# A change to a kernel

A Trainium2 kernel in raw Bass. Each change is traced through the code before it is run; then its result is given, and at the end why.

## The inputs

The reference program's inputs, by name, type and shape:

~~~text
x: float32 [8, 1024, 128]
adj: float32 [1024, 1024]
L0_gnn_W1: float32 [256, 128]
L0_gnn_b1: float32 [256]
L0_gnn_g1: float32 [256]
L0_gnn_be1: float32 [256]
L0_gnn_W2: float32 [128, 256]
L0_gnn_b2: float32 [128]
L0_gnn_g2: float32 [128]
L0_gnn_be2: float32 [128]
L1_gnn_W: float32 [128, 128]
L1_gnn_b_lin: float32 [128]
L1_gnn_b: float32 [128]
L2_gnn_W1: float32 [128, 128]
L2_gnn_b1: float32 [128]
L2_gnn_W2: float32 [128, 128]
L2_gnn_b2: float32 [128]
L3_gnn_W: float32 [128, 128]
L3_gnn_a: float32 [256, 1]
~~~

## The kernel

This version passes the check below. Parts that the changes do not touch are left out, as marked.

~~~python
from contextlib import ExitStack, contextmanager
import concourse.bass as bass
from concourse import mybir
ALU = mybir.AluOpType
ACT = mybir.ActivationFunctionType
F32 = mybir.dt.float32
BF16 = mybir.dt.bfloat16
AX_X = mybir.AxisListType.X
P = 128
N = 1024
NT = N // P
RETIRED = []
@contextmanager
def semaphore(nc, name):
# ... lines 15 to 21 left out
def load_adjacency(nc, S, adj, tag="0"):
    with semaphore(nc, "adj_loaded" + tag) as adj_loaded, nc.Block() as block:
# ... lines 24 to 29 left out
def build_constants(nc, S):
    with semaphore(nc, "filled") as filled, semaphore(nc, "selected") as selected, nc.Block() as block:
# ... lines 32 to 39 left out
            nc.gpsimd.tensor_copy(S["ident16"][:, :], S["ident"][:, :]).then_inc(filled, 1)
            pool.wait_ge(filled, 3)
def clear_reflectors(nc, S):
    with semaphore(nc, "v_cleared") as v_cleared, nc.Block() as block:
# ... lines 44 to 47 left out
def build_laplacian(nc, S, gcn=False):
    A, L, ident = S["adj"], S["L"], S["ident"]
    with ExitStack() as ctx:
        tag = "g" if gcn else "l"
        sem = lambda n: ctx.enter_context(semaphore(nc, tag + n))
        turned = [ctx.enter_context(nc.psum_tensor(f"{tag}lap_turned{k}", [P, 2, 512], F32)) for k in range(2)]
        drow = ctx.enter_context(nc.psum_tensor(tag + "lap_drow", [P, 2, 512], F32))
        st = ctx.enter_context(nc.sbuf_tensor(tag + "lap_stat", [P, 12, NT], F32))
        junk = ctx.enter_context(nc.sbuf_tensor(tag + "lap_junk", [P, N], F32))
        dg = ctx.enter_context(nc.sbuf_tensor(tag + "lap_diag", [P, NT, P], F32))
        rows, cols, diag, deg, root, rinv, tmp, half, pos, dd = (st[:, i, :] for i in range(10))
        tr_done, tr_copied, summed, deg_ready, root_ready, dg_ready, row_ready = map(
            sem, ("lap_tr_done", "lap_tr_copied", "lap_summed", "lap_deg_ready", "lap_root_ready", "lap_dg_ready", "lap_row_ready"))
        chain = sem("lap_chain")
# ... lines 62 to 73 left out
                last = nc.tensor.matmul(drow[:, t // 4, (t % 4) * P:(t % 4) * P + P], S["ones"][:, :], dg[:, t, :],
                                        start=True, stop=True)
# ... lines 76 to 84 left out
        def _(dve):
            n = [0]
            def link(ins):
                n[0] += 1
                ins.then_inc(chain, 1)
                dve.wait_ge(chain, n[0])
# ... lines 91 to 102 left out
            dve.wait_ge(root_ready, 1)
# ... lines 104 to 116 left out
            for t in range(NT):
# ... lines 118 to 122 left out
                link(nc.vector.scalar_tensor_tensor(out=L[:, t, :], in0=L[:, t, :], scalar=half[:, t:t + 1],
                                                    in1=drow[:, :, :].rearrange("p a c -> p (a c)"), op0=ALU.mult, op1=ALU.mult))
                if gcn:
                    continue
                link(nc.vector.scalar_tensor_tensor(out=L[:, t, t * P:(t + 1) * P], in0=ident[:, :], scalar=dd[:, t:t + 1],
                                                    in1=L[:, t, t * P:(t + 1) * P], op0=ALU.mult, op1=ALU.add))
# ... lines 129 to 134 stand in the diff
    with ExitStack() as ctx:
        sem = lambda n: ctx.enter_context(semaphore(nc, "tri_" + n))
# ... lines 137 to 146 stand in the diff
        eS = sb("eS", [P, NB_P]); tauS = sb("tauS", [P, NB_P]); dS = sb("dS", [P, NB_P]); dq = sb("dq", [P, NB_P]); kS = sb("kS", [P, NB_P]); DS = sb("DS", [P, N])
        low = sb("low", [P, P]); half = sb("half", [P, P])
        PTa, PTb = (S["Y"][:, k, :] for k in range(2))
        ybank = ps("y", [P, 512]); rbank = ps("r", [P, 512]); kbank = ps("k", [P, 512]); pbank = ps("p", [P, 512])
        ring = [ps(f"ring{k}", [P, 512]) for k in range(4)]
# ... lines 152 to 164 stand in the diff
        panel_done, saved, window_ready, turned, turned_copied, prod_ready, updated, start_ready, low_ready, last_ready = map(
            sem, ("panel_done", "saved", "window_ready", "turned", "turned_copied", "prod_ready", "updated", "start_ready", "low_ready", "last_ready"))
        block = ctx.enter_context(nc.Block())
        LP = P // NB_P
        bodies = [(0, 0, 1, 1, NB_P), (0, 1, LP - 1, 0, NB_P)] + [(b, 0, LP, 0, NB_P) for b in range(1, NT - 1)] \
# ... lines 170 to 175 stand in the diff
        per_chunks = [len(chunks(bd[0])) if k != last_body else 0 for k, bd in enumerate(bodies)]
        count = [bd[2] for bd in bodies]
        chunks_before = [sum(per_chunks[i] * count[i] for i in range(k)) for k in range(len(bodies))]
        panels_before = [sum(count[:k]) for k in range(len(bodies))]
        xcol = lambda b: A[:, b:NT, XC:XC + 1].rearrange("p t o -> p (t o)")
        vcol = lambda b, s: A[:, b:NT, N + s:N + s + 1].rearrange("p t o -> p (t o)")
        wcol = lambda b, s: A[:, b:NT, N + NB_P + s:N + 3 * NB_P + s + 1:2 * NB_P]
        v_w = lambda b: A[:, b:NT, N:N + 2 * NB_P].rearrange("p t (f s) -> p t f s", f=2)
        w_v = lambda t, s: A[:, t, N + NB_P:N + 3 * NB_P].rearrange("p (f s) -> p f s", f=2)[:, :, 0:s]
        @block.gpsimd
        def _(pool):
            nc.gpsimd.memset(low[:, :], 1.0).then_inc(low_ready, 1)
            nc.gpsimd.memset(Mw[:, :, :], 1.0).then_inc(low_ready, 1)
            nc.gpsimd.memset(half_M[:, :, :], 0.5).then_inc(low_ready, 1)
            nc.gpsimd.memset(Hw[:, :, :], 0.0).then_inc(low_ready, 1)
            nc.gpsimd.memset(half[:, :], 0.5).then_inc(low_ready, 1)
# ... lines 192 to 195 left out
            for k, (b, it0, cnt, s0, s1) in enumerate(bodies):
                T = NT - b
                with pool.Fori(0, cnt) as it:
                    pool.wait_ge(window_ready, it + (panels_before[k] + 1))
                    for s in range(s0, s1):
                        r = s - s0
                        col = BnS[:, s, 0:T] if s else Cw[:, b:NT, 0]
# ... lines 203 to 217 stand in the diff
        @block.tensor
        def _(pe):
            def four(out, lhsT, rhs, start=True, stop=True):
                for g in range(4):
                    last = nc.tensor.matmul(out[32 * g:32 * g + 32, :], lhsT, rhs, start=start, stop=stop)
                return last
            pe.wait_ge(low_ready, 7)
            for k, (b, it0, cnt, s0, s1) in enumerate(bodies):
                T = NT - b
                with pe.Fori(0, cnt) as it:
# ... lines 228 to 230 left out
                    for s in range(s0, s1):
                        r = s - s0
                        hot = Hw[:, s, 0:1].broadcast_to([P, 32])
                        def product(t):
# ... lines 235 to 238 left out
                            if t == T - 1:
                                last.then_inc(mv_ready, 1)
                        if r:
                            pe.wait_ge(x_ready, r)
                        four(pivot(s), hot, A[:, b, XC - 1:XC + 1]).then_inc(pivot_ready, 1)
                        first = T if T <= 2 else 1
                        if not few(T):
                            for t in range(first):
                                product(t)
# ... lines 248 to 253 stand in the diff
                            if r:
                                pe.wait_ge(w_ready, r)
                            four(rows(s), hot, w_v(b, s)).then_inc(rows_ready, 1)
                            for t in range(T):
                                last = four(coefs(s), A[:, b + t, XC:XC + 1].broadcast_to([P, 32]), w_v(b + t, s), start=(t == 0), stop=(t == T - 1))
# ... lines 259 to 264 stand in the diff
                            tm = t1 if s else tr[:, 0:NT * 32].rearrange("p (t m) -> p t m", m=32)[:, :, 0]
                            t0 = b if s else 0
                            for t in range(T):
                                last = four(kappa(s), gx[:, b + t:b + t + 1].broadcast_to([P, 32]), tm[:, t0 + t:t0 + t + 1], start=(t == 0), stop=(t == T - 1))
                            last.then_inc(kappa_ready, 1)
                            pe.wait_ge(zh_ready, r + 1)
# ... lines 271 to 283 stand in the diff
                        continue
                    pe.wait_ge(w_ready, s1 - s0)
                    for f in range(2):
                        for t in range(T):
                            last = nc.tensor.transpose(ring[2 * f + t // 4][:, (t % 4) * P:(t % 4) * P + P],
                                                       A[:, b + t, N + NB_P * f:N + NB_P * f + 4 * NB_P], ident[:, :])
# ... lines 290 to 298 left out
            pe.wait_ge(w_ready, S_)
            pe.wait_ge(x_ready, S_)
            four(rows(NB_P - 1), Hw[:, NB_P - 1, 0:1].broadcast_to([P, 32]), w_v(NT - 1, NB_P - 1)).then_inc(rows_ready, 1)
            pe.wait_ge(last_ready, 4)
            four(sigma, ones[:, 0:32], part[:, :]).then_inc(norm_ready, 1)
            for c in range(2):
                last = nc.tensor.matmul(ring[2 + c][:, :], ones[:, :], DS[:, c * 512:(c + 1) * 512], start=True, stop=True)
            last.then_inc(norm_ready, 1)
        @block.scalar
        def _(act):
            act.wait_ge(low_ready, 7)
            for k, (b, it0, cnt, s0, s1) in enumerate(bodies):
                T = NT - b
                with act.Fori(0, cnt) as it:
# ... lines 313 to 317 left out
                    nc.scalar.activation(Hw[:, :, 0], ident[:, bass.ds(r0, NB_P)], ACT.Copy)
                    nc.scalar.activation(hot2[:, :], ident[:, bass.ds(r0, NB_P)], ACT.Copy, scale=0.5)
                    nc.scalar.activation(Mw[:, :, 0], low[:, bass.ds(r0, NB_P)], ACT.Copy)
                    nc.scalar.activation(half_M[:, :, 0], low[:, bass.ds(r0, NB_P)], ACT.Copy, scale=0.5)
                    nc.scalar.activation(Cw[:, b:NT, :], A[:, b:NT, bass.ds(i0, NB_P)], ACT.Copy).then_inc(window_ready, 1)
                    for s in range(s0, s1):
# ... lines 324 to 336 stand in the diff
                    nc.scalar.activation(V[:, b:NT, bass.ds(j0, W)], A[:, b:NT, N + s0:N + s1], ACT.Copy).then_inc(saved, 1)
                    nc.scalar.activation(eB[:, bass.ds(j0, W)], eS[:, s0:s1], ACT.Copy, scale=2.0).then_inc(saved, 1)
                    nc.scalar.activation(hinv[:, bass.ds(j0, W)], tauS[:, s0:s1], ACT.Copy).then_inc(saved, 1)
                    nc.scalar.activation(DS[:, bass.ds(i0 + s0, W)], dS[:, s0:s1], ACT.Copy).then_inc(saved, 1)
# ... lines 341 to 347 left out
        def _(dve):
            V_ = nc.vector
            dve.wait_ge(low_ready, 7)
            V_.memset(tiny[:, :], 1e-30).then_inc(start_ready, 1)
            V_.memset(one_half[:, 0:1], 1.0).then_inc(start_ready, 1)
            V_.memset(one_half[:, 1:2], 0.5).then_inc(start_ready, 1)
# ... lines 354 to 362 left out
            for k, (b, it0, cnt, s0, s1) in enumerate(bodies):
                T = NT - b
                act_t = slice(b, NT)
                with dve.Fori(0, cnt) as it:
                    pn = it + panels_before[k]
                    links = 0
                    def mark(ins):
                        nonlocal links
                        links += 1
                        ins.then_inc(chain, 1)
                        return links
                    def after(m):
                        dve.wait_ge(chain, m)
                    dve.wait_ge(window_ready, pn + 1)
                    def norm(r):
                        if r:
                            dve.wait_ge(x_ready, r)
# ... lines 380 to 386 stand in the diff
                        c3 = lambda a: a[:, b * 2 * NB_P:b * 2 * NB_P + T * 2 * s].rearrange("p (t f s) -> p t f s", f=2, s=s)
                        spread = lambda a: a.rearrange("p (f s) -> p f s", f=2).unsqueeze(1).broadcast_to([P, T, 2, s])
# ... lines 389 to 521 stand in the diff
                    kk = mark(V_.tensor_tensor(eS[:, s0:s1], pair[:, s0:s1, 1], fl[:, s0:s1], ALU.mult))
                    mark(V_.tensor_tensor(dq[:, f0:s1], zS[:, f0:s1, 0], BnS[:, f0:s1, 0], ALU.subtract))
                    if s0 == 0:
                        mark(V_.tensor_tensor(dq[:, 0:1], zS[:, 0, 0:1], Cw[:, b, 0:1], ALU.subtract))
                    kd = mark(V_.tensor_tensor(tauS[:, s0:s1], pair[:, s0:s1, 1], s4[:, s0:s1, 0], ALU.mult))
                    if few(T):
                        kd = mark(V_.tensor_tensor(kS[:, s0:s1], kappas, s4[:, s0:s1, 1], ALU.mult))
                        kappas = kS[:, s0:s1]
                    after(kk)
                    kk = mark(V_.tensor_tensor(eS[:, s0:s1], pivots, eS[:, s0:s1], ALU.subtract))
                    after(kd)
                    V_.scalar_tensor_tensor(out=dS[:, s0:s1], in0=kappas, scalar=2.0, in1=dq[:, s0:s1], op0=ALU.mult, op1=ALU.subtract).then_inc(panel_done, 1)
# ... lines 534 to 536 left out
                    dve.wait_ge(x_ready, s1 - s0)
# ... lines 538 to 544 left out
                    for i, (m, c0, w) in enumerate(chunks(b)):
                        dve.wait_ge(prod_ready, it * per_chunks[k] + (chunks_before[k] + i + 1))
                        a = A[:, b + m, b * P + c0:b * P + c0 + w]
                        V_.tensor_tensor(a, a, ring[i % 4][:, 0:w], ALU.add).then_inc(updated, 1)
                    dve.wait_ge(saved, pn * 4 + 5)
            b = NT - 1
            L_ = NB_P - 1
            c3 = prodb[:, 0:2 * L_].rearrange("p (f s) -> p f s", f=2)
            dve.wait_ge(rows_ready, L_)
            dve.wait_ge(x_ready, L_)
            dve.wait_ge(w_ready, L_)
            dve.wait_ge(saved, 4 * sum(count) + 1)
            V_.tensor_tensor(c3, v_w(b)[:, 0, :, 0:L_], rows(L_).rearrange("p (f s) -> p f s", f=2), ALU.mult).then_inc(last_ready, 1)
            dve.wait_ge(last_ready, 1)
            V_.tensor_reduce(rowsum[:, b:NT], c3, mybir.AxisListType.XY, ALU.add).then_inc(last_ready, 1)
            dve.wait_ge(last_ready, 2)
            V_.tensor_tensor(DS[:, N - 1:N], Cw[:, b, NB_P - 1:NB_P], rowsum[:, b:NT], ALU.add).then_inc(last_ready, 1)
# ... lines 562 to 572 left out
D = 128
GR = NB * NT
def flat(ap):
    return ap.rearrange("p a c -> p (a c)")
def norm_relu(nc, S, tag):
    x, h = S["x"], S["h"]
    with ExitStack() as ctx:
        sem = lambda n: ctx.enter_context(semaphore(nc, f"ln{tag}_" + n))
        sb = lambda n, s: ctx.enter_context(nc.sbuf_tensor(f"ln{tag}_" + n, s, F32))
        tot = sb("tot", [P, GR]); mean = sb("mean", [P, GR]); ss = sb("ss", [P, GR]); var = sb("var", [P, GR])
        root = sb("root", [P, GR]); inv = sb("inv", [P, GR]); sq = sb("sq", [P, 2, NT, D])
        chain, centred, squared, summed, var_ready, root_ready = map(
            sem, ("chain", "centred", "squared", "summed", "var_ready", "root_ready"))
# ... lines 586 to 627 left out
def load_rows(nc, S, x):
    with semaphore(nc, "x_loaded") as x_loaded, nc.Block() as block:
# ... lines 630 to 634 left out
def store_rows(nc, S, out):
    with semaphore(nc, "out_stored") as out_stored, nc.Block() as block:
# ... lines 637 to 641 left out
def gcn_layer(nc, S, prm):
    x, h, aT = S["x"], S["h"], S["aT"]
    F2, CH, NC = 2, 512, 2 * NB
    with ExitStack() as ctx:
        sem = lambda n: ctx.enter_context(semaphore(nc, "gcn_" + n))
        sb = lambda n, s: ctx.enter_context(nc.sbuf_tensor("gcn_" + n, s, F32))
# ... lines 648 to 651 left out
        inv = sb("inv", [P, F2]); sc = sb("sc", [P, F2]); bi = sb("bi", [P, F2])
# ... lines 653 to 786 left out
def attention_layer(nc, S, prm, dot):
    x, h, adj, ident = S["x"], S["h"], S["adj"], S["ident"]
    tag = "dot_" if dot else "gat_"
    T = NT
    with ExitStack() as ctx:
        sem = lambda n: ctx.enter_context(semaphore(nc, tag + n))
        sb = lambda n, s: ctx.enter_context(nc.sbuf_tensor(tag + n, s, F32))
# ... lines 794 to 797 left out
        tiny = sb("tiny", [P, 1]); mx = sb("mx", [P, NT]); nm = sb("nm", [P, NT]); sm = sb("sm", [P, NT]); ri = sb("ri", [P, NT]); s1 = sb("s1", [P, NT]); s2 = sb("s2", [P, N])
# ... lines 799 to 825 left out
        def _(pe):
# ... lines 827 to 829 left out
            with pe.Fori(0, NB) as b:
# ... lines 831 to 849 left out
                def turn(t):
                    pe.wait_ge(ex_ready, b * T + (t + 1))
                    for k in range(2):
                        if t:
                            pe.wait_ge(p_copied, b * (2 * T) + (2 * t - 1 + k))
                        for u in range(4):
                            last = nc.tensor.transpose(psP[k][:, u * P:(u + 1) * P], pr[:, t % 2, (4 * k + u) * P:(4 * k + u + 1) * P], ident[:, :])
                        last.then_inc(p_turned, 1)
# ... lines 858 to 915 left out
        def _(dve):
# ... lines 917 to 921 left out
                V.tensor_scalar(rep[:, :], S["ones"][:, :], cols[:, 1:2], None, ALU.mult).then_inc(rep_ready, 1)
# ... lines 923 to 925 left out
            with dve.Fori(0, NB) as b:
# ... lines 927 to 939 left out
                def process(t):
# ... lines 941 to 950 left out
                    else:
# ... lines 952 to 956 left out
                        V.tensor_tensor_reduce(out=st, in0=m[:, :], in1=adj[:, t, :], scale=1.0, scalar=-3e38, op0=ALU.add, op1=ALU.max,
                                               accum_out=mx[:, t:t + 1]).then_inc(z_read, 1)
# ... lines 959 to 979 left out
        sb = lambda n, s: ctx.enter_context(nc.sbuf_tensor("spec_" + n, s, F32))
# ... lines 981 to 1055 left out
def turn_matrix(nc, S, src, dst, tag):
    with ExitStack() as ctx:
        pst = [ctx.enter_context(nc.psum_tensor(f"{tag}_ps{k}", [P, 2, 512], F32)) for k in range(4)]
        done = ctx.enter_context(semaphore(nc, tag + "_done"))
# ... lines 1060 to 1079 left out
def back_transform(nc, S):
    V_, U = S["V"], S["U"]
    with ExitStack() as ctx:
        sem = lambda n: ctx.enter_context(semaphore(nc, "bt_" + n))
        sb = lambda n, s: ctx.enter_context(nc.sbuf_tensor("bt_" + n, s, F32))
        root = sb("root", [P, N])
# ... lines 1086 to 1089 left out
        rooted, scaled, gram_done, tri_ready, chain, mm, cp, vt_done, vt_copied, c_done, c_copied, u_done, u_sub, sel = (sem(k) for k in names)
# ... lines 1091 to 1199 left out
def eigenvalues(nc, S):
# ... lines 1201 to 1211 left out
    with ExitStack() as ctx:
        sem = lambda n: ctx.enter_context(semaphore(nc, "ev_" + n))
        sb = lambda n, s, d=F32: ctx.enter_context(nc.sbuf_tensor("ev_" + n, s, d))
# ... lines 1215 to 1228 left out
        spread = [ctx.enter_context(nc.psum_tensor(f"ev_spread{k}", [P, 512], F32))[:, 0:ROWS * W] for k in range(4)]
# ... lines 1230 to 1301 left out
        def _(dve):
# ... lines 1303 to 1340 left out
            for q in range(NPASS):
# ... lines 1342 to 1351 left out
                with dve.Fori(0, NG // PACK) as it:
                    k = 0
                    def mark(ins):
                        nonlocal k
                        k += 1
                        ins.then_inc(chain, 1)
                        return k
                    def after(m):
                        dve.wait_ge(chain, m)
                    mark(V.tensor_copy(dG[:, :], dH[:, bass.ds(it * (PACK * GRP), PACK * GRP)]))
                    kk = mark(V.tensor_copy(ne2G[:, :], ne2H[:, bass.ds(it * (PACK * GRP), PACK * GRP)]))
                    ready = [kk, kk]
                    for y in range(PACK):
                        z = y % 2
                        for s in range(GRP):
# ... lines 1367 to 1372 left out
                            for c, h in enumerate(halves):
                                after(ku[c])
                                ins = V.scalar_tensor_tensor(out=seq[:, z, s + 2, h], in0=seq[:, z, s, h], scalar=ne2G[:, i:i + 1], in1=u[:, h],
# ... lines 1376 to 1382 left out
                        for c, h in enumerate(halves):
                            after(ready[c])
                            ins = V.tensor_reduce(mx[:, h], seq[:, z, GRP:GRP + 2, h].rearrange("p s w -> p w s"), AX_X, ALU.max, apply_absolute_value=True)
# ... lines 1386 to 1449 left out
        sb = lambda n, s, d=F32: ctx.enter_context(nc.sbuf_tensor("vec_" + n, s, d))
# ... lines 1451 to 1462 left out
        t1, t2, t3, t4 = (sb(f"t{k}", [P, NT, J]) for k in range(1, 5)); pF = sb("pF", [P, 2, 2, NT]); pB = sb("pB", [P, 2, 2, NT])
# ... lines 1464 to 1469 left out
        chain, tables, gamma_ready, abs_ready, right_ready, right_scaled, z_ready, norm_ready, root_ready, factor_ready, scaled = map(
            sem, ("chain", "tables", "gamma_ready", "abs_ready", "right_ready", "right_scaled", "z_ready", "norm_ready", "root_ready", "factor_ready", "scaled"))
# ... lines 1472 to 1499 left out
            def mark(ins):
                n[0] += 1
                ins.then_inc(chain, 1)
                return n[0]
            def after(m):
                dve.wait_ge(chain, m)
# ... lines 1506 to 1760 left out
        sb = lambda n, s, d=F32: ctx.enter_context(nc.sbuf_tensor(n, s, d))
        mat = lambda n, k=N: nc.sbuf_tensor(n, [P, NT, k], F32)
        S = {"ident": sb("ident", [P, P]), "ident16": sb("ident16", [P, P], BF16), "ones": sb("ones", [P, P]), "deg": sb("deg", [P, NT]),
             "x": sb("x", [P, GR, D])}
# ... lines 1765 to 1838 left out
~~~

## The check

Each version is built for the chip and then run in the instruction-level simulator with its race detector on. The run must end, and the outputs must be finite and agree with the reference within bounds. A version can fail by a data race, a semaphore race, a deadlock, NaN or inf, wrong values, a read of memory that it has not written, or a refusal by the build. The simulator fills memory that was never written with NaN and refuses most reads of bytes that still belong to an earlier tile.

## Change 1, to the kernel above

~~~diff
--- before.py
+++ after.py
@@ -129,6 +129,7 @@
 NB_P = 32
 PADC = 5 * NB_P + 16
 XC = N + 5 * NB_P + 1
+FILL = {6: 8, 5: 10, 4: 8, 3: 10, 2: 12, 1: 12}
 def tridiagonalise(nc, S):
     A, V, ident, ones = S["L"], S["V"], S["ident"], S["ones"]
     dB, eB, hinv = S["dB"], S["eB"], S["hinv"]
@@ -137,10 +138,11 @@
         sb = lambda n, s, d=F32: ctx.enter_context(nc.sbuf_tensor("tri_" + n, s, d))
         ps = lambda n, s: ctx.enter_context(nc.psum_tensor("tri_" + n, s, F32))
         xm = sb("xm", [P, NT]); vm = sb("vm", [P, NT]); x2 = sb("x2", [P, NT]); x3 = sb("x3", [P, NT])
-        gx = sb("gx", [P, NT]); fB = sb("fB", [P, NT]); hm = sb("hm", [P, NT]); Bc = sb("Bc", [P, NT]); vmc = sb("vmc", [P, NT]); zh = sb("zh", [P, NT])
+        gx = sb("gx", [P, NT]); fB = sb("fB", [P, NT]); nB = sb("nB", [P, NT]); Bc = sb("Bc", [P, NT]); sM = sb("sM", [P, NT])
+        Cf = sb("Cf", [P, NT]); vmc = sb("vmc", [P, NT]); zh = sb("zh", [P, NT]); q1 = sb("q1", [P, NT])
         rowsum = sb("rowsum", [P, NT]); corr = sb("corr", [P, NT]); t1 = sb("t1", [P, NT]); qa = sb("qa", [P, NT]); q = sb("q", [P, NT])
-        zS = sb("zS", [P, NB_P, NT]); BnS = sb("BnS", [P, NB_P, NT]); part = sb("part", [P, 1]); kp = sb("kp", [P, 1]); kpc = sb("kpc", [P, 1]); x4 = sb("x4", [P, NT]); flm = sb("flm", [P, 1]); mu = sb("mu", [P, 1]); tiny = sb("tiny", [P, 1])
-        sg = sb("sg", [P, 1]); rt = sb("rt", [P, 1]); sgn2 = sb("sgn2", [P, 1]); aa = sb("aa", [P, 2]); one_half = sb("one_half", [P, 2]); fl = sb("fl", [P, NB_P]); s4 = sb("s4", [P, NB_P, 2])
+        zS = sb("zS", [P, NB_P, NT]); BnS = sb("BnS", [P, NB_P, NT]); part = sb("part", [P, 1]); kp = sb("kp", [P, 1]); mu = sb("mu", [P, 1]); tiny = sb("tiny", [P, 1])
+        sg = sb("sg", [P, 1]); rt = sb("rt", [P, 1]); S2 = sb("S2", [P, 1]); sgn2 = sb("sgn2", [P, 1]); aa = sb("aa", [P, 2]); one_half = sb("one_half", [P, 2]); fl = sb("fl", [P, NB_P]); s4 = sb("s4", [P, NB_P, 2])
         pair = sb("pair", [P, NB_P, 2]); inv = sb("inv", [P, 2])
         prodb = sb("prodb", [P, NT * 2 * NB_P]); prodc = sb("prodc", [P, NT * 2 * NB_P]); tr = sb("tr", [P, NT * 32])
         Cw = sb("Cw", [P, NT, NB_P]); Hw = sb("Hw", [P, NB_P, NT]); Mw = sb("Mw", [P, NB_P, NT]); hot2 = sb("hot2", [P, NB_P]); half_M = sb("half_M", [P, NB_P, NT])
@@ -152,13 +154,14 @@
         y = ybank[:, 0:NT * 32]; rows = lambda s: rbank[:, 0:2 * s]; coefs = lambda s: ring[0][:, 0:2 * s]; sigma = ring[1][:, 0:1]; c_sum = ring[2][:, 0:1]
         pivot = lambda s: pbank[:, 2 * s:2 * s + 2]
         kappa = lambda s: kbank[:, s:s + 1]
-        names = ("x_ready", "norm_part", "norm_ready", "pivot_ready", "root_ready", "rows_ready", "coefs_ready", "mv_ready", "xm_ready", "inv_ready", "c4_ready",
-                 "vm_ready", "vmc_ready", "v_ready", "w_ready", "kappa_part", "corr_part", "gx_ready", "t_ready", "zh_ready", "kappa_ready", "z_ready", "c_ready",
-                 "fl_ready", "Bn_ready", "pool_step", "chain")
+        sigma_v = kbank[:, NB_P:NB_P + 1]
+        names = ("x_ready", "norm_part", "norm_ready", "pivot_ready", "root_ready", "rows_ready", "coefs_ready", "mv_ready", "xm_ready", "inv_ready", "s4_ready",
+                 "sM_ready", "vm_ready", "v_ready", "w_ready", "kappa_part", "kappa_ready", "z_ready", "c_ready", "Bn_ready", "pool_step", "chain",
+                 "fl_ready", "Cf_ready", "sum_ready", "gx_ready", "t_ready", "vmc_ready", "zh_ready", "norm_again")
         handles = tuple(sem(n) for n in names)
-        (x_ready, norm_part, norm_ready, pivot_ready, root_ready, rows_ready, coefs_ready, mv_ready, xm_ready, inv_ready, c4_ready,
-         vm_ready, vmc_ready, v_ready, w_ready, kappa_part, corr_part, gx_ready, t_ready, zh_ready, kappa_ready, z_ready, c_ready,
-         fl_ready, Bn_ready, pool_step, chain) = handles
+        (x_ready, norm_part, norm_ready, pivot_ready, root_ready, rows_ready, coefs_ready, mv_ready, xm_ready, inv_ready, s4_ready,
+         sM_ready, vm_ready, v_ready, w_ready, kappa_part, kappa_ready, z_ready, c_ready, Bn_ready, pool_step, chain,
+         fl_ready, Cf_ready, sum_ready, gx_ready, t_ready, vmc_ready, zh_ready, norm_again) = handles
         numbers = sorted(h.num for h in handles)
         starts = [i for i, v in enumerate(numbers) if i == 0 or numbers[i - 1] != v - 1]
         step_ranges = [range(numbers[i], numbers[j - 1] + 1) for i, j in zip(starts, starts[1:] + [len(numbers)])]
@@ -170,6 +173,7 @@
             + [(NT - 1, 0, LP - 1, 0, NB_P), (NT - 1, LP - 1, 1, 0, NB_P - 1)]
         last_body = len(bodies) - 1
         few = lambda T: T <= 4
+        idle = lambda T: FILL.get(T, 0)
         def chunks(b):
             T = NT - b
             return [(m, c0, min(512, T * P - c0)) for m in range(T) for c0 in range(0, T * P, 512)]
@@ -203,15 +207,19 @@
                         if r:
                             pool.wait_ge(x_ready, r)
                         nc.gpsimd.tensor_tensor(xm[:, b:NT], xcol(b), Mw[:, s, 0:T], ALU.mult).then_inc(xm_ready, 1)
-                        pool.wait_ge(fl_ready, r + 1)
-                        nc.gpsimd.tensor_scalar(flm[:, :], fl[:, s:s + 1], -1.0, None, ALU.add).then_inc(pool_step, 1)
-                        pool.wait_ge(pool_step, 4 * r + 1)
-                        nc.gpsimd.tensor_scalar(hm[:, b:NT], half_M[:, s, 0:T], flm[:, :], None, ALU.mult).then_inc(pool_step, 1)
-                        if s:
-                            pool.wait_ge(Bn_ready, r + 1 if s0 else r)
-                        nc.gpsimd.tensor_scalar(fB[:, b:NT], col, fl[:, s:s + 1], None, ALU.mult).then_inc(pool_step, 1)
-                        pool.wait_ge(pool_step, 4 * r + 2)
-                        nc.gpsimd.tensor_tensor(Bc[:, b:NT], col, hm[:, b:NT], ALU.mult).then_inc(pool_step, 1)
+                        if few(T):
+                            pool.wait_ge(fl_ready, r + 1)
+                            nc.gpsimd.tensor_scalar(Cf[:, b:NT], Cw[:, b:NT, s], fl[:, s:s + 1], None, ALU.mult).then_inc(Cf_ready, 1)
+                            if s:
+                                pool.wait_ge(sum_ready, r + 1 if s0 else r)
+                                nc.gpsimd.tensor_tensor(col, Cw[:, b:NT, s], rowsum[:, b:NT], ALU.add).then_inc(Bn_ready, 1)
+                        else:
+                            pool.wait_ge(Bn_ready, r + 1)
+                            nc.gpsimd.tensor_scalar(fB[:, b:NT], col, fl[:, s:s + 1], None, ALU.mult).then_inc(pool_step, 1)
+                            pool.wait_ge(pool_step, 3 * r + 1)
+                            nc.gpsimd.tensor_tensor(nB[:, b:NT], fB[:, b:NT], col, ALU.subtract).then_inc(pool_step, 1)
+                            pool.wait_ge(pool_step, 3 * r + 2)
+                            nc.gpsimd.tensor_tensor(Bc[:, b:NT], nB[:, b:NT], half_M[:, s, 0:T], ALU.mult).then_inc(pool_step, 1)
                         pool.wait_ge(vm_ready, r + 1)
                         nc.gpsimd.tensor_tensor(A[:, b:NT, N + s:N + s + 4 * NB_P + 1:2 * NB_P], vm[:, b:NT].unsqueeze(2).broadcast_to([P, T, 3]),
                                                 Hw[:, s, 0:T].unsqueeze(2).broadcast_to([P, T, 3]), ALU.add).then_inc(v_ready, 1)
@@ -248,6 +256,7 @@
                         pe.wait_ge(norm_part, r + 1)
                         four(sigma, ones[:, 0:32], part[:, :]).then_inc(norm_ready, 1)
                         if few(T):
+                            four(sigma_v, ones[:, 0:32], part[:, :]).then_inc(norm_again, 1)
                             for t in range(first):
                                 product(t)
                         if s:
@@ -259,6 +268,8 @@
                             last.then_inc(coefs_ready, 1)
                         for t in range(first, T):
                             product(t)
+                        for _ in range(idle(T)):
+                            nc.tensor.matmul(ring[3][:, 0:P], S["ident16"][:, :], S["ident16"][:, :], start=True, stop=True)
                         if few(T):
                             pe.wait_ge(gx_ready, r + 1)
                             pe.wait_ge(t_ready, r + 1)
@@ -271,13 +282,9 @@
                             for t in range(T):
                                 four(c_sum, gx[:, b + t:b + t + 1].broadcast_to([P, 32]), zh[:, b + t:b + t + 1], start=(t == 0), stop=False)
                         else:
-                            if s:
-                                pe.wait_ge(corr_part, r + 1 if s0 else r)
-                                four(kappa(s), half[:, 0:32], kpc[:, :], stop=False)
-                                four(c_sum, half[:, 0:32], kpc[:, :], stop=False)
                             pe.wait_ge(kappa_part, r + 1)
-                            four(kappa(s), half[:, 0:32], kp[:, :], start=(s == 0)).then_inc(kappa_ready, 1)
-                            four(c_sum, half[:, 0:32], kp[:, :], start=(s == 0), stop=False)
+                            four(kappa(s), half[:, 0:32], kp[:, :]).then_inc(kappa_ready, 1)
+                            four(c_sum, half[:, 0:32], kp[:, :], stop=False)
                         pe.wait_ge(z_ready, r + 1)
                         four(c_sum, hot2[:, s:s + 1].broadcast_to([P, 32]), zS[:, s, 0:1], start=False).then_inc(c_ready, 1)
                     if k == last_body:
@@ -324,13 +331,19 @@
                         r = s - s0
                         act.wait_ge(norm_ready, r + 1)
                         nc.scalar.activation(mu[:, :], sigma, ACT.Sqrt, bias=tiny[:, :]).then_inc(root_ready, 1)
+                        if not few(T):
+                            act.wait_ge(s4_ready, r + 1)
+                            nc.scalar.activation(sM[:, b:NT], half_M[:, s, 0:T], ACT.Copy, scale=s4[:, s, 0:1]).then_inc(sM_ready, 1)
                         act.wait_ge(xm_ready, r + 1)
                         act.wait_ge(inv_ready, r + 1)
                         nc.scalar.activation(vm[:, b:NT], xm[:, b:NT], ACT.Copy, scale=inv[:, 1:2]).then_inc(vm_ready, 1)
                         if few(T):
-                            act.wait_ge(c4_ready, r + 1)
+                            act.wait_ge(s4_ready, r + 1)
                             act.wait_ge(vm_ready, r + 1)
                             nc.scalar.activation(vmc[:, b:NT], vm[:, b:NT], ACT.Copy, scale=s4[:, s, 1:2]).then_inc(vmc_ready, 1)
+                            tm = t1[:, b:NT] if s else tr[:, 0:T * 32].rearrange("p (t m) -> p t m", m=32)[:, :, 0]
+                            act.wait_ge(t_ready, r + 1)
+                            nc.scalar.activation(zh[:, b:NT], tm, ACT.Copy, scale=s4[:, s, 1:2]).then_inc(zh_ready, 1)
                     act.wait_ge(panel_done, pn + 1)
                     W = s1 - s0
                     j0 = i0 + (s0 - 1)
@@ -380,7 +393,8 @@
                         X = xcol(b)
                         V_.tensor_tensor_reduce(out=x2[:, act_t], in0=X, in1=X, scale=1.0, scalar=0.0, op0=ALU.mult, op1=ALU.add,
                                                 accum_out=part[:, 0:1]).then_inc(norm_part, 1)
-                    norm(0)
+                    if few(T):
+                        norm(0)
                     for s in range(s0, s1):
                         r = s - s0
                         X = xcol(b); H_ = Hw[:, s, 0:T]; z = zS[:, s, 0:T]
@@ -389,133 +403,132 @@
                         trc = tr[:, 0:T * 32].rearrange("p (t m) -> p t m", m=32)[:, :, 0]
                         tm = t1[:, act_t] if s else trc
                         f1 = fl[:, s:s + 1]; c4 = s4[:, s, 0:1]; c4h = s4[:, s, 1:2]
-                        pre = r + 1 if s0 else r
-                        done = {}
-                        def sign():
+                        if few(T):
+                            pre = r + 1 if s0 else r
                             dve.wait_ge(pivot_ready, r + 1)
-                            done["sg"] = mark(V_.tensor_scalar(sg[:, :], pivot(s)[:, 1:2], 0.0, -0.5, ALU.is_ge, ALU.add))
-                        def root():
+                            k_sg = mark(V_.tensor_scalar(sg[:, :], pivot(s)[:, 1:2], 0.0, -0.5, ALU.is_ge, ALU.add))
+                            dve.wait_ge(norm_again, r + 1)
+                            V_.tensor_scalar(f1, pivot(s)[:, 1:2], pivot(s)[:, 1:2], sigma_v, ALU.mult, ALU.is_lt).then_inc(fl_ready, 1)
+                            after(k_sg)
+                            mark(V_.tensor_scalar(sgn2[:, :], sigma_v, sg[:, :], None, ALU.mult))
                             dve.wait_ge(root_ready, r + 1)
-                            done["rt"] = mark(V_.reciprocal(rt[:, :], mu[:, :]))
-                            V_.tensor_scalar(f1, pivot(s)[:, 1:2], pivot(s)[:, 1:2], sigma, ALU.mult, ALU.is_lt).then_inc(fl_ready, 1)
-                            after(done["sg"])
-                            mark(V_.tensor_scalar(sgn2[:, :], sigma, sg[:, :], None, ALU.mult))
-                            done["a"] = mark(V_.scalar_tensor_tensor(out=aa[:, :], in0=mu[:, :].broadcast_to([P, 2]), scalar=sg[:, :], in1=pivot(s), op0=ALU.mult, op1=ALU.add))
-                        def pair_():
-                            after(done["a"])
-                            done["pair"] = mark(V_.scalar_tensor_tensor(out=pair[:, s, :], in0=rt[:, :].broadcast_to([P, 2]), scalar=sgn2[:, :], in1=aa[:, :], op0=ALU.mult, op1=ALU.add))
-                        def inverse():
-                            after(done["pair"])
+                            mark(V_.reciprocal(rt[:, :], mu[:, :]))
+                            kk = mark(V_.scalar_tensor_tensor(out=aa[:, :], in0=mu[:, :].broadcast_to([P, 2]), scalar=sg[:, :], in1=pivot(s), op0=ALU.mult, op1=ALU.add))
+                            if s:
+                                dve.wait_ge(rows_ready, pre)
+                                k_b = mark(V_.tensor_tensor(c3(prodb), v_w(b)[:, :, :, 0:s], spread(rows(s)), ALU.mult))
+                            after(kk)
+                            kk = mark(V_.scalar_tensor_tensor(out=pair[:, s, :], in0=rt[:, :].broadcast_to([P, 2]), scalar=sgn2[:, :], in1=aa[:, :], op0=ALU.mult, op1=ALU.add))
+                            if s:
+                                dve.wait_ge(coefs_ready, pre)
+                                k_c = mark(V_.tensor_tensor(c3(prodc), v_w(b)[:, :, :, 0:s], spread(coefs(s)), ALU.mult))
+                                after(k_b)
+                                V_.tensor_reduce(rowsum[:, act_t], c3(prodb), mybir.AxisListType.XY, ALU.add).then_inc(sum_ready, 1)
+                            after(kk)
                             V_.reciprocal(inv[:, :], pair[:, s, :]).then_inc(inv_ready, 1)
-                        def g_x():
-                            dve.wait_ge(inv_ready, r + 1)
-                            V_.scalar_tensor_tensor(out=gx[:, act_t], in0=X, scalar=inv[:, 0:1], in1=H_, op0=ALU.mult, op1=ALU.add).then_inc(gx_ready, 1)
-                        def scale():
-                            dve.wait_ge(inv_ready, r + 1)
-                            dve.wait_ge(fl_ready, r + 1)
-                            V_.scalar_tensor_tensor(out=s4[:, s, :], in0=one_half[:, :], scalar=inv[:, 0:1], in1=f1.broadcast_to([P, 2]), op0=ALU.mult, op1=ALU.mult).then_inc(c4_ready, 1)
-                        def row_products():
-                            dve.wait_ge(rows_ready, pre)
-                            done["pb"] = mark(V_.tensor_tensor(c3(prodb), v_w(b)[:, :, :, 0:s], spread(rows(s)), ALU.mult))
-                        def row_sum():
-                            after(done["pb"])
-                            done["rs"] = mark(V_.tensor_reduce(rowsum[:, act_t], c3(prodb), mybir.AxisListType.XY, ALU.add))
-                        def column():
-                            after(done["rs"])
-                            V_.tensor_tensor(BnS[:, s, 0:T], Cw[:, act_t, s], rowsum[:, act_t], ALU.add).then_inc(Bn_ready, 1)
-                        def coef_products():
-                            dve.wait_ge(coefs_ready, pre)
-                            done["pc"] = mark(V_.tensor_tensor(c3(prodc), v_w(b)[:, :, :, 0:s], spread(coefs(s)), ALU.mult))
-                        def correction():
-                            after(done["pc"])
-                            done["co"] = mark(V_.tensor_reduce(corr[:, act_t], c3(prodc), mybir.AxisListType.XY, ALU.add))
-                        def turn():
+                            if s:
+                                after(k_c)
+                                k_c = mark(V_.tensor_reduce(corr[:, act_t], c3(prodc), mybir.AxisListType.XY, ALU.add))
                             dve.wait_ge(mv_ready, r + 1)
                             ins = V_.transpose(tr[:, 0:T * 32], y[:, 0:T * 32])
                             if s:
-                                done["tr"] = mark(ins)
+                                k_t = mark(ins)
                             else:
                                 ins.then_inc(t_ready, 1)
-                        def total():
-                            after(done["tr"])
-                            V_.tensor_tensor(tm, trc, corr[:, act_t], ALU.add).then_inc(t_ready, 1)
-                        def masked():
+                            dve.wait_ge(inv_ready, r + 1)
+                            V_.scalar_tensor_tensor(out=gx[:, act_t], in0=X, scalar=inv[:, 0:1], in1=H_, op0=ALU.mult, op1=ALU.add).then_inc(gx_ready, 1)
+                            dve.wait_ge(fl_ready, r + 1)
+                            V_.scalar_tensor_tensor(out=s4[:, s, :], in0=one_half[:, :], scalar=inv[:, 0:1], in1=f1.broadcast_to([P, 2]), op0=ALU.mult, op1=ALU.mult).then_inc(s4_ready, 1)
+                            if s:
+                                after(k_t)
+                                V_.tensor_tensor(tm, trc, corr[:, act_t], ALU.add).then_inc(t_ready, 1)
+                                dve.wait_ge(Cf_ready, r + 1)
+                                dve.wait_ge(sum_ready, pre)
+                                k_f = mark(V_.scalar_tensor_tensor(out=fB[:, act_t], in0=rowsum[:, act_t], scalar=f1, in1=Cf[:, act_t], op0=ALU.mult, op1=ALU.add))
+                                after(k_f)
+                                col, colf = BnS[:, s, 0:T], fB[:, act_t]
+                            else:
+                                dve.wait_ge(Cf_ready, r + 1)
+                                col, colf = Cw[:, act_t, 0], Cf[:, act_t]
+                            dve.wait_ge(s4_ready, r + 1)
                             dve.wait_ge(t_ready, r + 1)
-                            done["qa"] = mark(V_.tensor_tensor(qa[:, act_t], tm, (Mw if few(T) else half_M)[:, s, 0:T], ALU.mult))
-                        def z_half():
-                            dve.wait_ge(c4_ready, r + 1)
-                            V_.tensor_scalar(zh[:, act_t], tm, c4h, None, ALU.mult).then_inc(zh_ready, 1)
-                        def z_():
-                            dve.wait_ge(pool_step, 4 * r + 3)
+                            V_.scalar_tensor_tensor(out=z, in0=tm, scalar=c4, in1=colf, op0=ALU.mult, op1=ALU.add).then_inc(z_ready, 1)
+                            if s:
+                                dve.wait_ge(Bn_ready, pre)
+                            dve.wait_ge(z_ready, r + 1)
+                            kk = mark(V_.tensor_tensor(q1[:, act_t], z, col, ALU.subtract))
+                            after(kk)
+                            kk = mark(V_.tensor_tensor(q[:, act_t], q1[:, act_t], half_M[:, s, 0:T], ALU.mult))
+                            dve.wait_ge(vmc_ready, r + 1)
+                            dve.wait_ge(kappa_ready, r + 1)
+                            after(kk)
+                            V_.scalar_tensor_tensor(out=X, in0=vmc[:, act_t], scalar=kappa(s), in1=q[:, act_t], op0=ALU.mult, op1=ALU.subtract).then_inc(x_ready, 1)
+                            if s + 1 < s1:
+                                norm(r + 1)
+                            dve.wait_ge(v_ready, r + 1)
+                            dve.wait_ge(c_ready, r + 1)
+                            V_.scalar_tensor_tensor(out=wcol(b, s), in0=vcol(b, s).unsqueeze(2).broadcast_to([P, T, 2]), scalar=c_sum, in1=z.unsqueeze(2).broadcast_to([P, T, 2]),
+                                                    op0=ALU.mult, op1=ALU.subtract).then_inc(w_ready, 1)
+                        else:
+                            norm(r)
+                            dve.wait_ge(pivot_ready, r + 1)
+                            k_sg = mark(V_.tensor_scalar(sg[:, :], pivot(s)[:, 1:2], 0.0, -0.5, ALU.is_ge, ALU.add))
+                            def turn():
+                                dve.wait_ge(mv_ready, r + 1)
+                                return mark(V_.transpose(tr[:, 0:T * 32], y[:, 0:T * 32]))
+                            dve.wait_ge(root_ready, r + 1)
+                            kk = mark(V_.reciprocal(rt[:, :], mu[:, :]))
+                            ins = V_.tensor_scalar(f1, pivot(s)[:, 1:2], pivot(s)[:, 1:2], sigma, ALU.mult, ALU.is_lt)
+                            if s:
+                                k_fl = mark(ins)
+                                dve.wait_ge(rows_ready, r + 1 if s0 else r)
+                                k_b = mark(V_.tensor_tensor(c3(prodb), v_w(b)[:, :, :, 0:s], spread(rows(s)), ALU.mult))
+                            else:
+                                ins.then_inc(Bn_ready, 1)
+                            after(kk)
+                            kk = mark(V_.scalar_tensor_tensor(out=S2[:, :], in0=rt[:, :], scalar=sigma, in1=mu[:, :], op0=ALU.mult, op1=ALU.add))
+                            if s:
+                                after(k_b)
+                                k_b = mark(V_.tensor_reduce(rowsum[:, act_t], c3(prodb), mybir.AxisListType.XY, ALU.add))
+                            after(kk)
+                            kk = mark(V_.scalar_tensor_tensor(out=pair[:, s, :], in0=S2[:, :].broadcast_to([P, 2]), scalar=sg[:, :], in1=pivot(s), op0=ALU.mult, op1=ALU.add))
+                            if s:
+                                dve.wait_ge(coefs_ready, r + 1 if s0 else r)
+                                k_c = mark(V_.tensor_tensor(c3(prodc), v_w(b)[:, :, :, 0:s], spread(coefs(s)), ALU.mult))
+                            after(kk)
+                            V_.reciprocal(inv[:, :], pair[:, s, :]).then_inc(inv_ready, 1)
+                            if s:
+                                after(k_b)
+                                V_.tensor_tensor(BnS[:, s, 0:T], Cw[:, act_t, s], rowsum[:, act_t], ALU.add).then_inc(Bn_ready, 1)
+                                after(k_c)
+                                k_c = mark(V_.tensor_reduce(corr[:, act_t], c3(prodc), mybir.AxisListType.XY, ALU.add))
+                            dve.wait_ge(inv_ready, r + 1)
+                            if not s:
+                                dve.wait_ge(Bn_ready, r + 1)
+                            V_.tensor_scalar(c4, inv[:, 0:1], f1, None, ALU.mult).then_inc(s4_ready, 1)
+                            k_t = mark(V_.scalar_tensor_tensor(out=gx[:, act_t], in0=X, scalar=inv[:, 0:1], in1=H_, op0=ALU.mult, op1=ALU.add))
+                            k_t = turn()
+                            after(k_t)
+                            if s:
+                                k_t = mark(V_.tensor_tensor(tm, trc, corr[:, act_t], ALU.add))
+                                after(k_t)
+                            dve.wait_ge(s4_ready, r + 1)
+                            V_.scalar_tensor_tensor(out=x3[:, act_t], in0=tm, scalar=c4, in1=gx[:, act_t], op0=ALU.mult, op1=ALU.mult,
+                                                    accum_out=kp[:, 0:1]).then_inc(kappa_part, 1)
+                            dve.wait_ge(sM_ready, r + 1)
+                            kk = mark(V_.tensor_tensor(qa[:, act_t], tm, sM[:, act_t], ALU.mult))
+                            dve.wait_ge(pool_step, 3 * r + 3)
                             V_.scalar_tensor_tensor(out=z, in0=tm, scalar=c4, in1=fB[:, act_t], op0=ALU.mult, op1=ALU.add).then_inc(z_ready, 1)
-                        def q_():
-                            dve.wait_ge(pool_step, 4 * r + 4)
-                            after(done["qa"])
-                            done["q"] = mark(V_.scalar_tensor_tensor(out=q[:, act_t], in0=qa[:, act_t], scalar=c4h if few(T) else c4, in1=Bc[:, act_t], op0=ALU.mult, op1=ALU.add))
-                        sign()
-                        root()
-                        if few(T):
-                            if s:
-                                row_products()
-                            pair_()
-                            if s:
-                                row_sum()
-                                coef_products()
-                            inverse()
-                            if s:
-                                column()
-                                correction()
-                            g_x()
-                            scale()
-                            turn()
-                            if s:
-                                total()
-                            masked()
-                            z_half()
-                            z_()
-                            q_()
-                            dve.wait_ge(vmc_ready, r + 1)
-                        else:
-                            if s:
-                                row_products()
-                            pair_()
-                            if s:
-                                row_sum()
-                                coef_products()
-                            inverse()
-                            if s:
-                                column()
-                                correction()
-                            g_x()
-                            scale()
-                            dve.wait_ge(gx_ready, r + 1)
-                            dve.wait_ge(c4_ready, r + 1)
-                            if s:
-                                after(done["co"])
-                                V_.scalar_tensor_tensor(out=x4[:, act_t], in0=corr[:, act_t], scalar=c4, in1=gx[:, act_t], op0=ALU.mult, op1=ALU.mult,
-                                                        accum_out=kpc[:, 0:1]).then_inc(corr_part, 1)
-                            turn()
-                            if s:
-                                after(done["tr"])
-                            else:
-                                dve.wait_ge(t_ready, r + 1)
-                            V_.scalar_tensor_tensor(out=x3[:, act_t], in0=trc, scalar=c4, in1=gx[:, act_t], op0=ALU.mult, op1=ALU.mult,
-                                                    accum_out=kp[:, 0:1]).then_inc(kappa_part, 1)
-                            if s:
-                                total()
-                            masked()
-                            z_()
-                            q_()
+                            after(kk)
+                            kk = mark(V_.tensor_tensor(q[:, act_t], qa[:, act_t], Bc[:, act_t], ALU.add))
                             dve.wait_ge(vm_ready, r + 1)
-                        dve.wait_ge(kappa_ready, r + 1)
-                        after(done["q"])
-                        V_.scalar_tensor_tensor(out=X, in0=(vmc if few(T) else vm)[:, act_t], scalar=kappa(s), in1=q[:, act_t], op0=ALU.mult, op1=ALU.subtract).then_inc(x_ready, 1)
-                        if s + 1 < s1:
-                            norm(r + 1)
-                        dve.wait_ge(v_ready, r + 1)
-                        dve.wait_ge(c_ready, r + 1)
-                        V_.scalar_tensor_tensor(out=wcol(b, s), in0=vcol(b, s).unsqueeze(2).broadcast_to([P, T, 2]), scalar=c_sum, in1=z.unsqueeze(2).broadcast_to([P, T, 2]),
-                                                op0=ALU.mult, op1=ALU.subtract).then_inc(w_ready, 1)
+                            dve.wait_ge(kappa_ready, r + 1)
+                            after(kk)
+                            V_.scalar_tensor_tensor(out=X, in0=vm[:, act_t], scalar=kappa(s), in1=q[:, act_t], op0=ALU.mult, op1=ALU.subtract).then_inc(x_ready, 1)
+                            dve.wait_ge(v_ready, r + 1)
+                            dve.wait_ge(c_ready, r + 1)
+                            V_.scalar_tensor_tensor(out=wcol(b, s), in0=vcol(b, s).unsqueeze(2).broadcast_to([P, T, 2]), scalar=c_sum, in1=z.unsqueeze(2).broadcast_to([P, T, 2]),
+                                                    op0=ALU.mult, op1=ALU.subtract).then_inc(w_ready, 1)
                     kappas = kbank[:, s0:s1]
                     pivots = pbank[:, 2 * s0:2 * s1].rearrange("p (s o) -> p s o", o=2)[:, :, 1]
                     f0 = max(s0, 1)
~~~

### Trace

1. Hunks in order.
- Adds `FILL`.
- SBUF: drops `hm`, `kpc`, `x4`, `flm`; adds `nB`, `sM`, `Cf`, `q1`, `S2`.
- `sigma_v = kbank[:, 32:33]`; new semaphores `s4_ready`, `sM_ready`, `Cf_ready`, `sum_ready`, `norm_again`; `c4_ready` and `corr_part` go.
- `idle(T)`.
- Pool: a few(T) branch writes `Cf` and `BnS`; the other writes `fB`, `nB`, `Bc`, with 3 `pool_step` increments per step.
- PE: second `four` into `sigma_v`; filler matmuls into `ring[3][:, 0:P]`; the `kpc` matmuls go.
- ACT: writes `sM` (T>4) and `zh` (T<=4).
- DVE: `norm(0)` only for few(T); the step is split into two branches.

2. `sigma_v` and bank `kbank`, few(T). PE writes `sigma_v` after `norm_part >= r+1`. Earlier DVE reads of `kbank` are `fl`, `sgn2` and X (`kappa(s-1)`) of step r-1. `norm(r)` waits `x_ready >= r`, so X is complete. `sgn2` is covered by `after(kk)` on the later mark of `aa`; `fl` by `dve.wait_ge(fl_ready, r+1)`. PE writes `kappa(s)` after `gx_ready`, which comes behind `inv_ready` and so behind `sgn2`. Is `fl` complete at that point? The wait on `fl_ready` stands after `gx`, but the chain wait on `aa`, a later instruction on the in-order DVE queue, stands before it. The `start=True` on `sigma_v` clears bits while no `kappa` group is open, and data stays. At the panel end `kS` reads `kappas`; the next `norm(0)` follows the `saved` wait, behind `panel_done`. Closed.

3. Filler matmuls. T=8 and 7 give none; T=6 gives 8, T=5 10, down to T=1 12. bf16 by bf16 into fp32 PSUM, 128 columns: legal, and `ident16` is written in `build_constants`. Who else uses `ring[3]`? DVE reads `ring[i % 4]` in the update of the previous panel. For T=6 there are 12 chunks and chunk 11 reads `ring[3]`. The first fillers of the next panel follow PE's wait `norm_part >= 1`. The norm instruction is issued after those reads on DVE, with only `saved` waited between. The `ring[1]` write (`sigma`) hangs on the same wait. Any wait on `updated` would lie in left-out lines, so this stays slightly open. The panel's own transposes into `ring[2*f + t//4]` are later matmuls on PE with nothing reading in between.

4. Counts, T>4. `Bn_ready`: s=0 gets its increment from `fl`, s>0 from `BnS`, one per step. Body 0 starts at s0=1: r=0, s=1, pool waits 1, and `BnS` supplies it. `pool_step` waits are 1, 2 at r=0 and 94, 95 at r=31; DVE waits 3r+3 = 96 at r=31. All are reached. Pool reads `fl[:, s]` behind `Bn_ready`; `after(kk)` on `S2` (a later mark than `k_fl`) precedes `BnS`. Covered.

5. Cycle, T>4? ACT order: Sqrt, `sM` (waits `s4_ready`), `vm`. `s4` needs only `inv`, which needs `root_ready`. DVE waits `sM_ready` after `s4`. PE waits `w_ready >= r` before `rows`; `wcol` of r-1 is issued before `norm(r)`, needing `v_ready` and `c_ready` of r-1, both issued earlier. No cycle.

6. PSUM collisions, T>4. ACT reads `sigma` in Sqrt; DVE reads it in `fl` and `S2` after `root_ready`. PE rewrites it after `norm_part` of the next step, behind `x_ready`. `c_sum` (ring[2]): `wcol` of r-1 reads it, PE's next write follows `kappa_part`, and PE has waited `w_ready >= r` for r>0. `y`: `product(0)` follows `x_ready >= r`, after the transpose. In few(T) DVE no longer reads `ring[1]`; PE rewrites it after `norm_part`, which follows `root_ready` of the step before.

7. WAR in SBUF, T>4. `sM` of step r+1 is written after `s4_ready`, long after `qa` of step r (chain waited before `q`). `fB` is read by `z` of step r; pool rewrites it after `Bn_ready >= r+2`, and pool has waited `x_ready >= r+1`. Is `z` complete? X is later on DVE, and PE waits `z_ready` before `c_ready`, which DVE waits before `wcol`, ahead of the next `Bn_ready` increment. `Bc` is read by `q`, and X waits on `q`. `kp`: PE reads for `c_sum` finish before `c_ready`. `gx`: `k_t` is overwritten by `turn()`, a higher mark that covers it. `norm(r)` now follows `wcol`; `part` was read by PE before `root_ready`. Closed.

8. Values, T>4. Old: `Bc = col*half_M*(fl-1)`; new: `(col*fl - col)*half_M`. Equal. Old `q = tm*half_M*c4 + Bc`; new `tm*(half_M*c4) + Bc`. Equal. Old `pair = rt*sigma*sg + mu*sg + pivot`; new `(rt*sigma + mu)*sg + pivot`. Equal. `kp` now sums `tm = trc + corr`, replacing `kpc + kp`. `c4 = inv0*fl` as before; `s4[:, s, 1]` is unwritten here, but its readers are all under few(T).

9. Counts and cycle, few(T). `sum_ready` and `Bn_ready` increment for s>0 only and are waited at `pre` (r, since s0=0): s=1 waits 1, s=31 waits 31. `Cf_ready`, `t_ready`, `zh_ready`, `vmc_ready` get one per step. ACT's `zh` waits `t_ready`; DVE gives it before waiting on `Cf_ready`. X needs `vmc_ready` and `kappa_ready`, neither behind `zh`. PE's `c_sum` waits `zh_ready`, then `z_ready`. No cycle.

10. Hazards, few(T). `corr` is read by `tm` after `after(k_t)`, a mark above `k_c`. ACT reads `tm` for `zh` of step r; DVE rewrites `tr` in step r+1 after it waited `c_ready`, which follows `zh_ready`. ACT rewrites `zh` after `t_ready` of r+1, also behind `c_ready`. Pool reads `rowsum`; DVE waits `Bn_ready` before X, ahead of the next reduce. Pool rewrites `Cf` after `x_ready >= r`; `fB` is chain-waited, and for s=0 `z` is waited by `z_ready`. `vmc` reads `s4` after `s4_ready`. `dq` reads `BnS` after the last `Bn_ready` wait. `fl` uses three PSUM operands; two are pointer scalars, which the Trainium skill, "PSUM — Partial Sum Buffer", excludes from the one-input limit.

11. Values, few(T). `z = tm*c4 + (rowsum*fl + Cw*fl) = tm*c4 + col*fl`, as before. New `q = (z - col)*half_M = tm*c4*half_M + col*(fl-1)*half_M`. Old: `tm*Mw*c4h + Bc`, with `Mw*c4h = half_M*c4`. Equal.

12. Semaphore clears. The handles rise from 27 to 30, and `step_ranges` is built from them. The clear itself is in left-out lines. Every new semaphore is waited at its full count by a consumer that feeds `x_ready`, `w_ready` or `v_ready`: `xm_ready` by ACT, `sum_ready` by pool and DVE. The total number of free semaphores cannot be formed from the printed lines.

13. Weighing. No printed line leads to a certain fault, and the algebra agrees in both branches. The riskiest new accesses are the PE write of `sigma_v` into the bank DVE reads `kappa` from, closed by `pe.wait_ge(norm_part, r + 1)` behind `dve.wait_ge(x_ready, r)`, and the fillers in `ring[3]` after the update reads, whose ordering partly lies in left-out lines. A race there is possible; a pass is the forecast.

Verdict before the run: it passes the check (chance of passing: 66 in 100).

### Result

The version passed the check. It also gave the right result on a Trainium2 chip.

## Why change 1 passed

A near version failed with a data race:

~~~text
PsumBankConflict: PSUM bank conflict (core 0): Activation READ(tri_ring1) and the earlier DVE READ(tri_ring1) both use PSUM bank 5, partitions 0-31, and nothing orders them: the earlier instruction is DVE instruction #12869 and engine Activation is only synchronized with DVE instructions through #12867.
[cut]
~~~

From that version to this one:

~~~diff
--- before.py
+++ after.py
@@ -155,11 +155,12 @@
         pivot = lambda s: pbank[:, 2 * s:2 * s + 2]
         kappa = lambda s: kbank[:, s:s + 1]
+        sigma_v = kbank[:, NB_P:NB_P + 1]
         names = ("x_ready", "norm_part", "norm_ready", "pivot_ready", "root_ready", "rows_ready", "coefs_ready", "mv_ready", "xm_ready", "inv_ready", "s4_ready",
                  "sM_ready", "vm_ready", "v_ready", "w_ready", "kappa_part", "kappa_ready", "z_ready", "c_ready", "Bn_ready", "pool_step", "chain",
-                 "fl_ready", "Cf_ready", "sum_ready", "gx_ready", "t_ready", "vmc_ready", "zh_ready")
+                 "fl_ready", "Cf_ready", "sum_ready", "gx_ready", "t_ready", "vmc_ready", "zh_ready", "norm_again")
         handles = tuple(sem(n) for n in names)
         (x_ready, norm_part, norm_ready, pivot_ready, root_ready, rows_ready, coefs_ready, mv_ready, xm_ready, inv_ready, s4_ready,
          sM_ready, vm_ready, v_ready, w_ready, kappa_part, kappa_ready, z_ready, c_ready, Bn_ready, pool_step, chain,
-         fl_ready, Cf_ready, sum_ready, gx_ready, t_ready, vmc_ready, zh_ready) = handles
+         fl_ready, Cf_ready, sum_ready, gx_ready, t_ready, vmc_ready, zh_ready, norm_again) = handles
         numbers = sorted(h.num for h in handles)
         starts = [i for i, v in enumerate(numbers) if i == 0 or numbers[i - 1] != v - 1]
@@ -256,4 +257,5 @@
                         four(sigma, ones[:, 0:32], part[:, :]).then_inc(norm_ready, 1)
                         if few(T):
+                            four(sigma_v, ones[:, 0:32], part[:, :]).then_inc(norm_again, 1)
                             for t in range(first):
                                 product(t)
@@ -406,8 +408,8 @@
                             dve.wait_ge(pivot_ready, r + 1)
                             k_sg = mark(V_.tensor_scalar(sg[:, :], pivot(s)[:, 1:2], 0.0, -0.5, ALU.is_ge, ALU.add))
-                            dve.wait_ge(norm_ready, r + 1)
-                            V_.tensor_scalar(f1, pivot(s)[:, 1:2], pivot(s)[:, 1:2], sigma, ALU.mult, ALU.is_lt).then_inc(fl_ready, 1)
+                            dve.wait_ge(norm_again, r + 1)
+                            V_.tensor_scalar(f1, pivot(s)[:, 1:2], pivot(s)[:, 1:2], sigma_v, ALU.mult, ALU.is_lt).then_inc(fl_ready, 1)
                             after(k_sg)
-                            mark(V_.tensor_scalar(sgn2[:, :], sigma, sg[:, :], None, ALU.mult))
+                            mark(V_.tensor_scalar(sgn2[:, :], sigma_v, sg[:, :], None, ALU.mult))
                             dve.wait_ge(root_ready, r + 1)
                             mark(V_.reciprocal(rt[:, :], mu[:, :]))
~~~

The riskiest place is `sigma`, in `ring[1]`. The few(T) branch moves `f1` and `sgn2` ahead of `dve.wait_ge(root_ready, r + 1)`. In the earlier kernel that wait kept DVE's reads of `sigma` behind ACT's Sqrt, and it still does so for T>4.

In the near version DVE waited on `norm_ready`, the same increment that releases `nc.scalar.activation(mu[:, :], sigma, ACT.Sqrt, ...)`. Both engines then read `tri_ring1` with nothing between them, as the message reports for bank 5, partitions 0-31. The ACT read is likely the Sqrt. DVE #12869 is likely `f1`, and #12867 likely the norm that raises `norm_part`.

The rule comes from the Trainium skill, "PSUM — Partial Sum Buffer": two engines may not use one bank and quadrant at once, reads against reads included. The message agrees. The near version on a chip: not run.

This version gives DVE its own copy: `four(sigma_v, ones[:, 0:32], part[:, :]).then_inc(norm_again, 1)` writes `kbank[:, NB_P:NB_P + 1]`, and no printed ACT line reads `kbank`. That write follows `pe.wait_ge(norm_part, r + 1)`, behind `dve.wait_ge(x_ready, r)`, so for r>0 the previous step's `kbank` reads have ended. At r=0 the norm skips that wait; there DVE's `saved` wait, behind `panel_done`, covers the previous panel's reads. The `kappa(s)` matmuls wait on `gx_ready`, behind `after(kk)` on `aa`, a later DVE instruction than `f1` and `sgn2`.

The trace in hindsight. The forecast was right. Steps 6 and 2 decided it, though neither named the ACT/DVE read pair as the purpose of `sigma_v`.

False steps:
- Step 3, "only `saved` waited between": `dve.wait_ge(window_ready, pn + 1)` also precedes the norm.
- Step 5, "`s4` needs only `inv`": it also reads `f1`, and follows `Bn_ready` (s=0) or `rows_ready` and `coefs_ready` (s>0).
- Step 6, "DVE no longer reads `ring[1]`": the update still reads `ring[i % 4]` at i=1 for T=2 to 4; only its in-step reads of `sigma` are gone.
- Step 12 gives `xm_ready` as one of the new semaphores: it already stands in the earlier kernel's `names`.

Steps 3 and 12 rested on left-out lines. The build accepted the 30 handles, and the race detector reported nothing on the `ring[3]` fillers or the clears, which settles both doubts for the check.

To carry over. When a DVE read of a PSUM value moves ahead of a wait, list every other engine that reads the same bank and quadrant, and check whether that wait was what ordered the two reads. Two readers on different engines released by the same PE increment are not ordered by it; if they share a bank and quadrant, one has to be ordered behind the other, as by a wait, or get a copy in another bank or quadrant.
